# A change to a kernel

A Trainium2 kernel in raw Bass. Each change is traced through the code before it is run; then its result is given, and at the end why.

## The kernel

This version passes the check below. Parts that the changes do not touch are left out, as marked.

~~~python
from contextlib import ExitStack
import concourse.bass as bass
from concourse import mybir
F32 = mybir.dt.float32
F32R = mybir.dt.float32r
F16 = mybir.dt.float16
I32 = mybir.dt.int32
U32 = mybir.dt.uint32
ALU = mybir.AluOpType
ACT = mybir.ActivationFunctionType
AX_X = mybir.AxisListType.X
P = 128
D = 256
KH = D // P
N = 6250
NE = 8
HD = 32
TILES = -(-N // P)
LAST_ROWS = N - (TILES - 1) * P
SUPER = 2
STEPS = -(-TILES // SUPER)
E = 106250
J = 18
SEG = J * P
MAX_EXTRA = -(-E // SEG) - 1
# ... lines 26 to 28 left out
TABLE_SCALE = 2048.0
LN_EPS = 1e-5
NORM_EPS = 1e-6
LB = 8
LBATCHES = (TILES - 1) // LB
# ... lines 34 to 40 left out
        self.sem, self.per = sem, per
    def wait(self, eng, step, k):
        value = step * self.per + k
        if isinstance(value, int) and value <= 0:
            return
        eng.wait_ge(self.sem, value)
class Chain:
    def __init__(self, sem, per):
        self.sem, self.per, self.step, self.k = sem, per, 0, 0
    def begin(self, step):
        self.step, self.k = step, 0
# ... lines 52 to 54 left out
    def wait(self, eng):
        eng.wait_ge(self.sem, self.step * self.per + self.k)
def rows_of(tile):
    return LAST_ROWS if isinstance(tile, int) and tile == TILES - 1 else P
def tiles_of(step):
    return TILES - SUPER * step if isinstance(step, int) and step == STEPS - 1 else SUPER
def gps_layer(nc, x_d, src_d, dst_d, w, out_d):
    with ExitStack() as ctx:
        def sb(name, shape, dt=F32):
            return ctx.enter_context(nc.sbuf_tensor(name, shape, dt))
        def sem(name):
            return ctx.enter_context(nc.semaphore(name))
        xn_d = nc.dram_tensor("xn_scratch", [N, D], F32).ap()
        table_d = nc.dram_tensor("table_scratch", [N, 2 * D], F16).ap()
        ctl_d = nc.dram_tensor("control_scratch", [TILES, 2], I32).ap()
        rest_d = nc.dram_tensor("rest_scratch", [TILES * P, D], F32).ap()
# ... lines 71 to 74 left out
        kvwo = sb("kvwo", [P, 2, KH, D], F32R)
# ... lines 76 to 78 left out
        wo = sb("wo", [P, KH, D])
        stage_w = sb("stage_w", [P, 2, 2 * KH, D])
# ... lines 81 to 86 left out
        bg1 = sb("bg1", [P, KH])
# ... lines 88 to 93 stand in the diff
        dst_stage = sb("dst_stage", [P, 2, J], I32)
# ... lines 95 to 98 left out
        ident = sb("ident", [P, P])
        headmask = sb("headmask", [P, P])
        ones = sb("ones", [P, P])
        control = sb("control", [1, TILES, 2], I32)
        most = sb("most", [1, 1], I32)
        area = sb("area", [P, 7168])
        lx = area[:, 0:4096].rearrange("p (b t c) -> p b t c", b=2, t=LB)
        tokT = sb("tokT", [P, 2, 2, KH, 2 * P], F32R)
        lxn = [v.rearrange("p (t c) -> p t c", t=LB) for v in
               (area[:, 4096:6144], onehot[:, :, :, :].rearrange("p u j c -> p (u j c)")[:, 0:2 * LB * D].bitcast(F32))]
        def two(n, k=512):
# ... lines 110 to 118 stand in the diff
        kb = two(512).rearrange("p (u c) -> p u c", u=2)
        kr = two(1024).rearrange("p (u c) -> p u c", u=2)
        kf = two(1536).rearrange("p (u c) -> p u c", u=2)
        kvm = two(2048, KH * P).rearrange("p (k c) -> p k c", k=KH)
        kvmT = two(2304, KH * P).rearrange("p (k c) -> p k c", k=KH)
# ... lines 124 to 139 left out
        lnm = sb("lnm", [P, 2, LB])
# ... lines 141 to 147 stand in the diff
        hT = sb("hT", [P, 2, KH, 2 * P], F32R)
# ... lines 149 to 166 left out
        prec = sb("prec", [P, SUPER])
        wtop = sb("wtop", [P, SUPER, 2])
# ... lines 169 to 181 stand in the diff
        s_row = [sem("chunk_rows0"), sem("chunk_rows1")]
# ... lines 183 to 189 left out
        s_kf, s_kva, s_kv1 = sem("k_features"), sem("kv_accumulated"), sem("v_ones")
        s_kvx, s_kvy = sem("kvwo_vector"), sem("kvwo_tensor")
        s_kvz = sem("kvwo_scalar")
# ... lines 193 to 196 left out
        s_table = sem("table_complete")
        s_xidx, s_xdst, s_xbase = sem("rest_indices"), sem("rest_dst"), sem("rest_loaded")
        s_xhot, s_xsum, s_xadd, s_xout = sem("rest_onehot"), sem("rest_summed"), sem("rest_added"), sem("rest_stored")
        s_xchain = sem("rest_chain")
        s_xgath = [sem(f"rest_gathered{j}") for j in range(J)]
        s_wrs = sem("router_weights_split")
        s_gate = sem("gate_passed")
        def count(name, per):
            return Count(sem(name), per)
# ... lines 206 to 218 stand in the diff
        c_ln, c_tok, c_acc = count("ln2_scales", 1), count("tokens_normed", 1), count("acc_started", 1)
        c_tk, c_khi, c_klo = count("tokT_in_psum", 1), count("tokT_hi", 1), count("tokT_lo", 1)
# ... lines 221 to 226 left out
        def rows(s):
            return P if tiles_of(s) == SUPER else LAST_ROWS
        def super_rows(dram, s):
            if tiles_of(s) == 1:
                return dram[s * SUPER * P:N, :]
            return dram[bass.ds(s * (SUPER * P), SUPER * P), :].rearrange("(t p) c -> p t c", p=P)
        def super_buf(buf, s):
            return buf[0:LAST_ROWS, 0, :] if tiles_of(s) == 1 else buf
        def cut(buf, s):
            return buf[0:rows(s), 0:tiles_of(s)]
        def tokens(buf, s):
# ... lines 238 to 277 stand in the diff
            with eng.Fori(1, TILES // 2) as r:
# ... lines 279 to 287 left out
        weights = [([w["wk"], w["wv"]], "kv"), ([w["wq"], w["wg1"]], "q1"), ([w["wg2"]], "g2")]
        weights += [([w["we1"][e], w["we2"][e]], e) for e in range(NE)]
        PIECES = [0]
        for sources, _ in weights:
            PIECES.append(PIECES[-1] + len(sources))
        def parts(n, part):
            key = weights[n][1]
            if key == "kv":
                dst = [wkv[:, part, :, 0:D], wkv[:, part, :, D:2 * D]]
            elif key == "q1":
                dst = [wq[:, part], wg1[:, part]]
            elif key == "g2":
                dst = [wg2[:, part]]
# ... lines 301 to 306 stand in the diff
        @block.sync
        def _(sp):
# ... lines 309 to 312 left out
            def load_x(b):
                if b >= 2:
                    sp.wait_ge(s_lxn, b - 1)
                to = lx[:, b % 2] if b < LBATCHES else lx[0:LAST_ROWS, b % 2, 0, :]
                sp.dma_start(to, batch(x_d, b)).then_inc(s_lx[b % 2], 16)
# ... lines 318 to 326 stand in the diff
            sp.dma_start(d_cur, dst_d[0:P * CHUNKS].rearrange("(p c) -> p c", p=P)).then_inc(s_dst, 16)
            sp.dma_start(d_next, dst_d[1:P * CHUNKS + 1].rearrange("(p c) -> p c", p=P)).then_inc(s_dst, 16)
            sp.dma_start(d_last, w["last_dst"].broadcast_to([TILES, CHUNKS])).then_inc(s_dst, 16)
            load_w(1)
            sp.dma_start(wo[:, :, :], w["wo"].rearrange("(k p) n -> p k n", p=P)).then_inc(s_wo, 16)
            for b in range(LBATCHES + 1):
# ... lines 333 to 338 left out
                sp.wait_ge(s_llo, b + 1)
# ... lines 340 to 347 stand in the diff
                    sp.wait_ge(s_ctlo, 16)
# ... lines 349 to 351 left out
            sp.sem_inc(s_table, 1)
            sp.wait_ge(s_most, 1)
# ... lines 354 to 359 left out
            with sp.If(extra > 0):
                with sp.Fori(0, TILES) as tile:
                    sp.dma_start(rest_d[bass.ds(tile * P, P), :], bout2[:, :]).then_inc(s_xout, 16)
                    sp.wait_ge(s_xout, 16)
                    sp.sem_clear(s_xout)
                with sp.Fori(0, extra) as k:
                    with sp.Fori(0, TILES) as tile:
# ... lines 367 to 376 stand in the diff
                start = start_of(tile)
                if not (isinstance(r, int) and r == 0):
# ... lines 379 to 386 left out
        def _(pool):
# ... lines 388 to 405 left out
            for b in range(P // HD):
# ... lines 407 to 413 stand in the diff
                if n == 1:
# ... lines 415 to 447 left out
        def _(act):
            act.dma_start(bkv[:, 0, :], w["bk"].broadcast_to([P, D])).then_inc(s_bias, 16)
            act.dma_start(bkv[:, 1, :], w["bv"].broadcast_to([P, D])).then_inc(s_bias, 16)
            act.dma_start(bout[:, :], w["bg2"].broadcast_to([P, D])).then_inc(s_bias, 16)
            act.dma_start(bout2[:, :], w["bo"].broadcast_to([P, D])).then_inc(s_bias, 16)
            act.dma_start(bq[:, :], w["bq"]).then_inc(s_bias, 16)
            act.dma_start(bg1[:, :], w["bg1"]).then_inc(s_bias, 16)
            act.dma_start(be1[:, :, :], w["be1"]).then_inc(s_bias, 16)
# ... lines 456 to 461 stand in the diff
                act.wait_ge(s_lrs, b + 1)
                if b >= 2:
                    act.wait_ge(s_lout[b % 2], 32 * (b // 2))
                for t in range(nt):
                    last = act.activation(lxn[b % 2][0:r, t, :], lx[0:r, b % 2, t, :], ACT.Identity,
                                          bias=lnm[0:r, b % 2, t:t + 1], scale=lrs[0:r, b % 2, t:t + 1])
                last.then_inc(s_lxn, 1)
# ... lines 469 to 478 stand in the diff
                wait_tile(act, s_mt, j - 1)
                src = xn_d[j * P:j * P + rows_of(j), :] if isinstance(j, int) else xn_d[bass.ds(j * P, P), :]
                act.dma_start(mxn[0:rows_of(j), u, :], src).then_inc(s_mxn[u], 16)
            def split_mix(j, u):
                r = rows_of(j)
                act.wait_ge(s_mt, j + 1)
                wait_tile(act, s_kvp, j - 1)
                act.activation(mxT[:, u, 0, :, 0:r], halves(ps_mt[u])[:, :, 0:r], ACT.Copy).then_inc(s_mhi, 1)
            def mix_tile(j, u):
# ... lines 488 to 493 left out
                wait_tile(act, s_kf, j - 1)
# ... lines 495 to 515 stand in the diff
                    for half in range(KH):
                        last = act.activation(tokens(gact[:, i % 2], s)[:, half], tokens(halves(ps_l1[i % 2]), s)[:, half],
# ... lines 518 to 525 left out
                elif key == "combT":
                    c_ct.wait(act, s, 1)
                    n = SUPER * P if tiles_of(s) == SUPER else LAST_ROWS
                    act.activation(combT[:, 0:n], ps_g[2][0:NE, 0:n], ACT.Copy).then_inc(c_ctc.sem, 1)
                elif key == "trans":
                    c_x1.wait(act, s, 0)
                    act.dma_start(super_buf(xs, s), super_rows(x_d, s)).then_inc(c_xs.sem, 16)
                    c_tx.wait(act, s, 1)
                    c_q.wait(act, s, 0)
# ... lines 535 to 544 stand in the diff
                    last.then_inc(c_qneg.sem, 1)
                    c_qneg.wait(act, s, 1)
                    act.activation(tokens(ex, s), tokens(ex, s), ACT.Exp, scale=-1.0).then_inc(c_qexp.sem, 1)
                elif key == "gin1":
                    c_w1.wait(act, s, 1)
                    c_rlo.wait(act, s, 0)
                    for half in range(KH):
                        last = act.activation(tokens(rT, s)[:, half], tokens(halves(ps_g[0]), s)[:, half], ACT.Relu,
                                              bias=bg1[:, half:half + 1])
                    last.then_inc(c_r.sem, 1)
# ... lines 555 to 573 stand in the diff
                    for t in range(tiles_of(s)):
                        last = act.activation(tok[0:rows(s), t, :], acc[0:rows(s), v, t, :], ACT.Identity,
                                              bias=gnm[0:rows(s), t:t + 1], scale=gy[0:rows(s), t:t + 1])
# ... lines 577 to 579 left out
                    act.activation(tokens(tokT[:, v, 0], s), tokens(halves(ps_g[0]), s), ACT.Copy).then_inc(c_khi.sem, 1)
                elif key == "router":
                    c_top.wait(act, s, 1)
                    for t in range(tiles_of(s)):
# ... lines 584 to 589 stand in the diff
            act.dma_start(super_rows(out_d, last), super_buf(acc[:, last % 2], last)).then_inc(c_out.sem, 16)
            act.wait_ge(c_out.sem, 16 * STEPS)
        @block.tensor
        def _(pe):
            pe.wait_ge(s_const, 9 + P // HD)
# ... lines 595 to 613 left out
            def transposes_mix(j, u):
                r = rows_of(j)
                if isinstance(j, int):
                    pe.wait_ge(s_mxn[u], 16 * (j // 2 + 1))
                else:
                    pe.wait_ge(s_mxn[u], j * 8 + (16 - 8 * u))
                wait_tile(pe, s_mlo, j - 1)
                for k in range(KH):
                    last = pe.transpose(halves(ps_mt[u])[:, k, 0:r], mxn[0:r, u, k * P:(k + 1) * P], ident[0:r, 0:r])
                last.then_inc(s_mt, 1)
# ... lines 624 to 635 left out
            def accumulate_mix(j, u):
                r = rows_of(j)
                pe.wait_ge(s_kf, j + 1)
                pe.wait_ge(s_kb, 2 * j + 2)
                for k in range(KH):
                    last = pe.matmul(ps_kva[k][:, 0:P + 1], kf[0:r, u, k * P:(k + 1) * P], vf[0:r, u, k, 0:P + 1],
                                     start=isinstance(j, int) and j == 0, stop=isinstance(j, int) and j == TILES - 1,
                                     skip_group_check=True)
                last.then_inc(s_kva, 1)
            def mix_tile(j, u):
                if not beyond(j + 1):
                    transposes_mix(j + 1, 1 - u)
# ... lines 648 to 669 stand in the diff
# ... lines 670 to 687 left out
            def transposes(bank_, src, s):
                r = rows(s)
                for t in range(tiles_of(s)):
                    for k in range(KH):
                        last = pe.transpose(halves(bank_)[:, k, t * P:t * P + r], src[0:r, t, k * P:(k + 1) * P],
                                            ident[0:r, 0:r])
                return last
            def stage(key, s, i, v):
# ... lines 696 to 721 left out
                elif key == "trans":
                    c_xn2.wait(pe, s, 16)
                    c_khi.wait(pe, s, 0)
                    c_klo.wait(pe, s, 0)
# ... lines 726 to 732 stand in the diff
                    c_accb.wait(pe, s, 0)
                    product_T(ps_g[2], wq, xT, s).then_inc(c_q.sem, 1)
                elif key == "gin1":
                    c_hhi.wait(pe, s, 1)
                    c_hlo.wait(pe, s, 1)
# ... lines 738 to 747 stand in the diff
# ... lines 748 to 752 left out
                elif key == "tokT":
                    c_tok.wait(pe, s, 1)
                    c_r.wait(pe, s, 1)
                    transposes(ps_g[0], tok, s).then_inc(c_tk.sem, 1)
# ... lines 757 to 763 stand in the diff
                        for wp, ap in PASSES:
                            for k in range(KH):
                                last = pe.matmul(ps_g[1][0:r, t * NE:(t + 1) * NE], tokT[:, v, ap, k, t * P:t * P + r],
                                                 wr[:, wp, k, :], start=n == 0, stop=n == len(PASSES) * KH - 1,
                                                 skip_group_check=True)
                                n += 1
                    last.then_inc(c_lg.sem, 1)
                elif key == "agg" and i < tiles_of(s):
                    c_h.wait(pe, s, i)
# ... lines 773 to 778 stand in the diff
# ... lines 779 to 790 left out
            def small_values():
                dve.wait_ge(s_bias, 160)
                dve.tensor_tensor(bout[:, :], bout[:, :], bout2[:, :], ALU.add).then_inc(s_bprep, 1)
                dve.wait_ge(s_bprep, 1)
# ... lines 795 to 801 stand in the diff
# ... lines 802 to 880 left out
            dve.wait_ge(s_wrs, 1)
            dve.tensor_tensor(wr[:, 1], wr_f[:, :, :], wr[:, 0].bitcast(F32), ALU.subtract).then_inc(s_wrs, 1)
            def relative(u, tile):
                return dve.tensor_scalar(dst_rel[:, u, :], dst_stage[:, u, :],
                                         tile_base[:, tile:tile + 1] if isinstance(tile, int) else tile_base[:, bass.ds(tile, 1)],
                                         None, ALU.subtract)
# ... lines 887 to 895 stand in the diff
                    with dve.Fori(0, TILES) as tile:
                        dve.wait_ge(s_xdst, 16)
                        dve.sem_clear(s_xdst)
                        relative(0, tile).then_inc(s_xchain, 1)
                        dve.wait_ge(s_xchain, 1)
                        onehots(0).then_inc(s_xhot, 1)
                        dve.wait_ge(s_xsum, 1)
# ... lines 903 to 912 stand in the diff
                dve.tensor_tensor(mxT[:, u, 1, :, 0:r], halves(ps_mt[u])[:, :, 0:r], mxT[:, u, 0, :, 0:r].bitcast(F32),
                                  ALU.subtract).then_inc(s_mlo, 1)
            def mix_tile(j, u):
# ... lines 916 to 919 left out
                wait_tile(dve, s_kva, j - 1)
                dve.tensor_tensor(kb[0:r, u, :], ps_kvp[u][0:r, 0:D], bkv[0:r, 0, :], ALU.add).then_inc(s_kb, 1)
                dve.tensor_tensor(vf[0:r, u, :, 0:P], halves(ps_kvp[u])[0:r, 1, :].rearrange("p (k c) -> p k c", k=KH),
                                  bkv[0:r, 1, :].rearrange("p (k c) -> p k c", k=KH), ALU.add).then_inc(s_kb, 1)
# ... lines 924 to 943 stand in the diff
            def lo_part(parts_, whole, s):
                return dve.tensor_tensor(tokens(parts_[:, 1], s), tokens(whole, s), tokens(parts_[:, 0], s).bitcast(F32), ALU.subtract)
            def stage(key, s, i, v):
                r, nt = rows(s), tiles_of(s)
                if key == "hot" and i < nt:
# ... lines 949 to 952 left out
# ... lines 953 to 971 stand in the diff
                elif key == "l2":
# ... lines 973 to 979 left out
                elif key == "bias2":
                    c_b2.wait(dve, s, 1)
                    c_acc.wait(dve, s, 1)
                    dve.tensor_tensor(cut(acc[:, v], s), cut(halves(ps_g[2]), s), cut(acc[:, v], s), ALU.add).then_inc(c_accb.sem, 1)
                elif key == "trans":
# ... lines 985 to 991 stand in the diff
                        last = dve.scalar_tensor_tensor(out=tokens(qf, s)[:, half], in0=tokens(halves(ps_g[2]), s)[:, half],
                                                        scalar=bq1[:, half:half + 1], in1=tokens(ex, s)[:, half],
                                                        op0=ALU.add, op1=ALU.max)
                    last.then_inc(c_qf.sem, 1)
                elif key == "gin1":
# ... lines 997 to 1007 stand in the diff
# ... lines 1008 to 1010 left out
                    dve.tensor_tensor(cut(xs, s), cut(xs, s), bout[0:r, :].rearrange("p (o c) -> p o c", o=1).broadcast_to([r, nt, D]),
                                      ALU.add).then_inc(c_xb.sem, 1)
# ... lines 1013 to 1035 left out
                elif key == "router":
# ... lines 1037 to 1066 left out
                    for n, pick in enumerate((pick0, pick1)):
                        inc(dve.tensor_tensor(pick[0:r, 0:nt, :], pick[0:r, 0:nt, :],
                                              wtop[0:r, 0:nt, n:n + 1].broadcast_to([r, nt, NE]), ALU.mult))
                    wait()
# ... lines 1071 to 1076 stand in the diff
           L0_ffn_w2, L0_ffn_b2):
# ... lines 1078 to 1104 left out
~~~

## The check

Each version is built for the chip and then run in the instruction-level simulator with its race detector on. The run must end, and the outputs must be finite and agree with the reference within bounds. A version can fail by a data race, a semaphore race, a deadlock, NaN or inf, wrong values, a read of memory that it has not written, or a refusal by the build. The simulator fills memory that was never written with NaN and refuses most reads of bytes that still belong to an earlier tile.

## Change 1, to the kernel above

~~~diff
--- before.py
+++ after.py
@@ -88,6 +88,7 @@
         be1 = sb("be1", [P, NE, KH])
         be2 = sb("be2", [NE, D])
         eps1 = sb("eps1", [P, 1])
+        own_scale = sb("own_scale", [P, 1])
         ring = sb("ring", [P, 2, J, 2 * D], F16)
         onehot = sb("onehot", [P, 2, J, P], F16)
         idx_stage = sb("idx_stage", [P, 2, J], I32)
@@ -110,9 +111,9 @@
             return area[:, n:n + k]
         def view(n):
             return two(n).rearrange("p (t c) -> p t c", t=2)
-        xs, xn2, xe, h = view(0), view(512), view(1024), view(1536)
-        rT, ex, qf, nrm = view(2048), view(2560), view(3072), view(3584)
-        qs, tok = view(4096), view(4608)
+        rT, ex, qf, tok, qs = view(0), view(512), view(1024), view(1536), view(2048)
+        h = [view(2560), view(3072)]
+        xa, xn2, xs = view(3584), view(4096), view(4608)
         acc = two(5120, 1024).rearrange("p (u t c) -> p u t c", u=2, t=2)
         gact = two(6144, 1024).rearrange("p (u t c) -> p u t c", u=2, t=2)
         mxn = two(0).rearrange("p (u c) -> p u c", u=2)
@@ -141,7 +142,7 @@
         cs = sb("cs", [P, 16])
         ctl_i = sb("ctl_i", [P, 2], I32)
         row_i = sb("row_i", [P, 2], I32)
-        ksm = sb("ksm", [P, KH, P])
+        ksm = sb("ksm", [P, KH, P // HD])
         ksum = sb("ksum", [P, KH])
         xT = sb("xT", [P, 2, KH, 2 * P], F32R)
         mxT = xT[:, :, :, :].rearrange("p a k c -> p (a k c)").rearrange("p (u a k c) -> p u a k c", u=2, a=2, k=KH)
@@ -169,13 +170,15 @@
         pick0 = sb("pick0", [P, SUPER, NE])
         pick1 = sb("pick1", [P, SUPER, NE])
         wr_f = sb("wr_f", [P, KH, NE])
+        n8 = sb("n8", [P, SUPER, KH, P // HD])
+        rn8 = sb("rn8", [P, SUPER, KH, P // HD])
         comb = sb("comb", [P, 2, SUPER, NE])
         combT = sb("combT", [NE, 2 * P])
         bank = [ctx.enter_context(nc.psum_tensor(f"bank{i}", [P, 512], F32)) for i in range(8)]
         ps_l1, ps_l2, ps_agg, ps_g = bank[0:2], bank[2:4], bank[4], bank[5:8]
         ps_kvp, ps_kva, ps_mt = bank[0:2], bank[2:4], bank[5:7]
         s_bias, s_wload, s_wo = sem("bias_loaded"), [sem("weights_loaded0"), sem("weights_loaded1")], sem("wo_loaded")
-        s_whi, s_wlo = sem("weight_hi"), sem("weight_lo")
+        s_whi, s_wlo, s_wlo2 = sem("weight_hi"), sem("weight_lo"), sem("weight_lo_late")
         s_const, s_bprep = sem("constants"), sem("biases_prepared")
         s_dst, s_ctlchain, s_viol = sem("dst_loaded"), sem("control_chain"), sem("violations_summed")
         s_ctlo, s_ctl, s_most = sem("control_stored"), sem("control_loaded"), sem("control_complete")
@@ -206,13 +209,14 @@
         c_rel, c_hot = count("dst_relative", 2), count("onehot_ready", 2)
         c_rest, c_xr = count("rest_reloaded", 16), count("rest_joined", 1)
         c_xs, c_xn2 = count("x_loaded", 16), count("xn_loaded", 16)
-        c_xe, c_agg, c_h = count("xn_scaled", 1), count("segment_summed", 2), count("h_ready", 2)
+        c_xa, c_agg, c_h = count("own_xn_loaded", 16), count("segment_summed", 2), count("h_ready", 2)
         c_hp = count("h_first_part", 2)
         c_tx, c_th = count("xT_in_psum", 1), count("hT_in_psum", 1)
         c_xhi, c_xlo = count("xT_hi", 1), count("xT_lo", 1)
         c_hhi, c_hlo = count("hT_hi", 1), count("hT_lo", 1)
         c_q, c_qneg, c_qexp, c_qf = count("q_product", 1), count("q_negative", 1), count("q_exp", 1), count("q_features", 1)
         c_w1, c_r, c_rhi, c_rlo = count("gin1_product", 1), count("gin1_relu", 1), count("gin1_hi", 1), count("gin1_lo", 1)
+        c_nx, c_nt = count("reciprocals_spread", 1), count("reciprocals_transposed", 1)
         c_n, c_ne, c_nr, c_qs = count("norm_product", 1), count("norm_eps", 1), count("norm_reciprocal", 1), count("q_normed", 1)
         c_qhi, c_qlo = count("q_hi", 1), count("q_lo", 1)
         c_o, c_xb, c_x1 = count("layer_product", 1), count("x_plus_bias", 1), count("residual1", 1)
@@ -238,40 +242,60 @@
             return buf[:, :, 0:(SUPER * P if tiles_of(s) == SUPER else LAST_ROWS)]
         def halves(b):
             return b[:, :].rearrange("p (t c) -> p t c", t=2)
-        ORDER = ["hot 0", "l1 0", "combT", "l1 1", "store", "bias2", "trans", "loadxn", "l1 2", "l2 0",
-                 "q", "l1 3", "l2 1", "gin1", "l1 4", "l2 2", "norm", "hot 1", "agg 0", "l1 5", "l2 3",
+        ORDER = ["hot 0", "l1 0", "combT", "l1 1", "store", "bias2", "trans", "loadxn", "loadxa", "l1 2", "l2 0",
+                 "q", "l1 3", "l2 1", "gin1", "l1 4", "l2 2", "norm", "hot 1", "agg 0", "l1 5", "l2 3", "norm2",
                  "out", "l1 6", "l2 4", "agg 1", "l1 7", "l2 5", "tokT", "l2 6", "router", "l2 7"]
-        STAGE = {"hot": "a", "agg": "a", "loadxn": "a", "l1": "m", "l2": "m", "combT": "m", "bias2": "m",
-                 "store": "m", "trans": "g", "q": "g", "gin1": "g", "norm": "g", "out": "g", "tokT": "g",
-                 "router": "g"}
+        STAGE = {"hot": "a", "agg": "a", "loadxa": "a", "l1": "m", "l2": "m", "combT": "m", "bias2": "m",
+                 "store": "m", "loadxn": "p", "trans": "g", "q": "g", "gin1": "g", "norm": "g", "norm2": "g",
+                 "out": "g", "tokT": "g", "router": "g"}
+        AHEAD = {"a": 2, "p": 1, "g": 0, "m": -1}
         LOOP_FROM = 2
-        TURNS = (STEPS - 1 - 2 - LOOP_FROM) // 2
+        TURNS = (STEPS - 1 - AHEAD["a"] - LOOP_FROM) // 2
         def main_program(eng, stage_fn):
-            def step(a, g, m, u):
+            def step(n, u):
                 for name in ORDER:
                     key, *arg = name.split()
-                    s = {"a": a, "g": g, "m": m}[STAGE[key]]
-                    if s is not None:
-                        stage_fn(key, s, int(arg[0]) if arg else None, 1 - u if STAGE[key] == "g" else u)
-            def alone(n):
-                step(*(n - k if 0 <= n - k < STEPS else None for k in range(3)), n % 2)
-            for n in range(LOOP_FROM + 2):
-                alone(n)
+                    ahead = AHEAD[STAGE[key]]
+                    s = n + ahead
+                    if not (isinstance(n, int) and not 0 <= s < STEPS):
+                        stage_fn(key, s, int(arg[0]) if arg else None, (u + ahead) % 2)
+            for n in range(LOOP_FROM):
+                step(n, n % 2)
             with eng.Fori(0, TURNS) as turn:
                 for b in range(2):
-                    step(*(turn * 2 + (LOOP_FROM + b + k) for k in (2, 1, 0)), b)
-            for n in range(LOOP_FROM + 2 + 2 * TURNS, STEPS + 2):
-                alone(n)
+                    step(turn * 2 + (LOOP_FROM + b), b)
+            for n in range(LOOP_FROM + 2 * TURNS, STEPS + 1):
+                step(n, n % 2)
+        EARLY_W = 7
+        BESIDE = {1: ("w", EARLY_W), 3: ("w", EARLY_W + 1), 5: ("w", EARLY_W + 2), 7: ("w", EARLY_W + 3),
+                  11: ("a", 0, 0), 21: ("a", 0, 1), 31: ("a", 1, 0), 41: ("a", 1, 1)}
         MIX_AHEAD = 3
-        MIX_TURNS = (TILES - 1 - MIX_AHEAD) // 2
-        def mix_program(eng, tile_fn):
-            tile_fn(0, 0)
-            tile_fn(1, 1)
-            with eng.Fori(1, MIX_TURNS) as turn:
-                tile_fn(turn * 2, 0)
-                tile_fn(turn * 2 + 1, 1)
-            for j in range(2 * MIX_TURNS, TILES):
-                tile_fn(j, j % 2)
+        MIX_LOOP = 8
+        def mix_program(eng, tile_fn, weight_fn, stage_fn):
+            def hook(j):
+                if j in BESIDE:
+                    kind, *arg = BESIDE[j]
+                    if kind == "w":
+                        weight_fn(*arg)
+                    else:
+                        s, i = arg
+                        if i == 0:
+                            stage_fn("loadxa", s, None, s % 2)
+                        stage_fn("hot", s, i, s % 2)
+                        stage_fn("agg", s, i, s % 2)
+            end = (TILES - 1 - MIX_AHEAD) // 2 * 2
+            j = 0
+            while j < TILES:
+                stop = min([t + 1 for t in BESIDE if t >= j] + [end])
+                if MIX_LOOP <= j < end and stop - j >= 4:
+                    with eng.Fori(j // 2, stop // 2) as turn:
+                        tile_fn(turn * 2, 0)
+                        tile_fn(turn * 2 + 1, 1)
+                    j = stop
+                else:
+                    tile_fn(j, j % 2)
+                    j += 1
+                hook(j - 1)
         def pair_program(eng, tile_fn):
             for u in range(2):
                 tile_fn(u, 0, u)
@@ -301,6 +325,9 @@
             else:
                 dst = [we1[:, part, key], we2[:, part, key]]
             return [(d, stage_w[:, n % 2, i * KH:(i + 1) * KH, :]) for i, d in enumerate(dst)]
+        def staged(n):
+            return [(source.rearrange("(k p) n -> p k n", p=P), stage_w[:, n % 2, i * KH:(i + 1) * KH, :])
+                    for i, source in enumerate(weights[n][0])]
         def loaded_pieces(n):
             return sum(PIECES[i + 1] - PIECES[i] for i in range(n % 2, n + 1, 2))
         block = ctx.enter_context(nc.Block())
@@ -318,9 +345,8 @@
             def load_w(n):
                 if n >= 2:
                     sp.wait_ge(s_wlo, PIECES[n - 1])
-                for i, source in enumerate(weights[n][0]):
-                    sp.dma_start(stage_w[:, n % 2, i * KH:(i + 1) * KH, :],
-                                 source.rearrange("(k p) n -> p k n", p=P)).then_inc(s_wload[n % 2], 16)
+                for source, to in staged(n):
+                    sp.dma_start(to, source).then_inc(s_wload[n % 2], 16)
             load_x(0)
             load_w(0)
             load_x(1)
@@ -340,8 +366,7 @@
                 rows16 = ltab[0:LAST_ROWS, b % 2, 0].rearrange("p h c -> p (h c)") if last else \
                     ltab[:, b % 2].rearrange("p t h c -> p t (h c)")
                 sp.dma_start(batch(table_d, b), rows16).then_inc(s_lout[b % 2], 16)
-                for n in range(2 * b + 2, min(2 * b + 4, len(weights))):
-                    load_w(n)
+                load_w(b + 2)
                 if b == 3:
                     sp.wait_ge(s_ctlchain, CTL_CHAIN)
                     sp.dma_start(ctl_d, ctl_i[0:TILES, :]).then_inc(s_ctlo, 16)
@@ -367,10 +392,10 @@
                         start = start_of(tile)
                         sp.dma_start(idx_stage[:, 0, :], segment(src_d, start + (k * SEG + SEG))).then_inc(s_xidx, 16)
                         sp.dma_start(dst_stage[:, 0, :], segment(dst_d, start + (k * SEG + SEG))).then_inc(s_xdst, 16)
-                        sp.dma_start(xe[:, 0, :], rest_d[bass.ds(tile * P, P), :]).then_inc(s_xbase, 16)
+                        sp.dma_start(xa[:, 0, :], rest_d[bass.ds(tile * P, P), :]).then_inc(s_xbase, 16)
                         sp.wait_ge(s_xadd, 1)
                         sp.sem_clear(s_xadd)
-                        sp.dma_start(rest_d[bass.ds(tile * P, P), :], xe[:, 0, :]).then_inc(s_xout, 16)
+                        sp.dma_start(rest_d[bass.ds(tile * P, P), :], xa[:, 0, :]).then_inc(s_xout, 16)
                         sp.wait_ge(s_xout, 16)
                         sp.sem_clear(s_xout)
             def indices(tile, r, u):
@@ -407,7 +432,7 @@
                 pool.wait_ge(s_const, 9 + b)
                 pool.memset(headmask[b * HD:(b + 1) * HD, b * HD:(b + 1) * HD], 1.0).then_inc(s_const, 1)
             pool.wait_ge(s_const, 9 + P // HD)
-            for n in range(len(weights)):
+            for n in range(EARLY_W):
                 pool.wait_ge(s_whi, PIECES[n + 1])
                 for (lo, whole), (hi, _) in zip(parts(n, 1), parts(n, 0)):
                     pool.tensor_tensor(out=lo, in0=whole, in1=hi.bitcast(F32), op=ALU.subtract).then_inc(s_wlo, 1)
@@ -456,6 +481,16 @@
             act.dma_start(be2[:, :], w["be2"]).then_inc(s_bias, 16)
             act.dma_start(eps1[:, :], w["eps"].broadcast_to([P, 1])).then_inc(s_bias, 16)
             act.dma_start(wr_f[:, :, :], w["wr"]).then_inc(s_bias, 16)
+            def weight_hi(n):
+                act.wait_ge(s_wload[n % 2], 16 * loaded_pieces(n))
+                for hi, whole in parts(n, 0):
+                    act.activation(hi, whole, ACT.Copy).then_inc(s_whi, 1)
+            def weight_beside(n):
+                weight_hi(n)
+                if EARLY_W < n < len(weights) - 1:
+                    act.wait_ge(s_wlo2, PIECES[n] - PIECES[EARLY_W])
+                    for source, to in staged(n + 1):
+                        act.dma_start(to, source).then_inc(s_wload[(n + 1) % 2], 16)
             for b in range(LBATCHES + 1):
                 nt = LB if b < LBATCHES else 1
                 r = P if b < LBATCHES else LAST_ROWS
@@ -469,10 +504,8 @@
                 act.wait_ge(s_lxn, b + 1)
                 act.activation(ltab[0:r, b % 2, 0:nt, 0, :], lxn[b % 2][0:r, 0:nt, :], ACT.Copy,
                                scale=TABLE_SCALE).then_inc(s_lhi, 1)
-                for n in range(2 * b, min(2 * b + 2, len(weights))):
-                    act.wait_ge(s_wload[n % 2], 16 * loaded_pieces(n))
-                    for hi, whole in parts(n, 0):
-                        act.activation(hi, whole, ACT.Copy).then_inc(s_whi, 1)
+                if b < EARLY_W:
+                    weight_hi(b)
             act.wait_ge(s_bias, 160)
             act.activation(wr[:, 0], wr_f[:, :, :], ACT.Copy).then_inc(s_wrs, 1)
             def load_mix(j, u):
@@ -495,21 +528,16 @@
                 act.activation(kr[0:r, u, :], kb[0:r, u, :], ACT.Relu, scale=-1.0).then_inc(s_kr, 1)
                 act.wait_ge(s_kr, j + 1)
                 act.activation(kr[0:r, u, :], kr[0:r, u, :], ACT.Exp, scale=-1.0).then_inc(s_ke, 1)
-            act.wait_ge(s_table, 1)
-            act.wait_ge(s_most, 1)
-            act_extra = act.value_load(most[0:1, 0:1], min_val=0, max_val=MAX_EXTRA)
-            load_mix(0, 0)
-            load_mix(1, 1)
-            split_mix(0, 0)
-            load_mix(2, 0)
-            mix_program(act, mix_tile)
-            act.wait_ge(s_kvy, 2)
-            act.activation(kvwo[:, 0, :, :], halves(ps_g[1]), ACT.Copy).then_inc(s_kvz, 1)
             def stage(key, s, i, v):
                 if key == "loadxn":
                     c_tx.wait(act, s, 0)
-                    c_xe.wait(act, s, 0)
                     act.dma_start(super_buf(xn2, s), super_rows(xn_d, s)).then_inc(c_xn2.sem, 16)
+                elif key == "loadxa":
+                    c_h.wait(act, s, 0)
+                    act.dma_start(super_buf(xa, s), super_rows(xn_d, s)).then_inc(c_xa.sem, 16)
+                    with act.If(act_extra > 0):
+                        c_th.wait(act, s, -1)
+                        act.dma_start(super_buf(h[v], s), super_rows(rest_d, s)).then_inc(c_rest.sem, 16)
                 elif key == "l1":
                     c_l1.wait(act, s, i + 1)
                     c_glo.wait(act, s, i - 1)
@@ -535,10 +563,11 @@
                     act.activation(tokens(xT[:, 0], s), tokens(halves(ps_g[0]), s), ACT.Copy).then_inc(c_xhi.sem, 1)
                     c_th.wait(act, s, 1)
                     c_w1.wait(act, s, 0)
-                    act.activation(tokens(hT[:, 0], s), tokens(halves(ps_g[1]), s), ACT.Copy).then_inc(c_hhi.sem, 1)
+                    act.activation(tokens(hT[:, 0], s), tokens(halves(ps_g[1]), s), ACT.Copy,
+                                   scale=1.0 / TABLE_SCALE).then_inc(c_hhi.sem, 1)
                 elif key == "q":
                     c_q.wait(act, s, 1)
-                    c_qf.wait(act, s, 0)
+                    c_nt.wait(act, s, 0)
                     for half in range(KH):
                         last = act.activation(tokens(ex, s)[:, half], tokens(halves(ps_g[2]), s)[:, half], ACT.Relu,
                                               bias=nbq[:, half:half + 1], scale=-1.0)
@@ -555,19 +584,14 @@
                     c_r.wait(act, s, 1)
                     c_o.wait(act, s, 0)
                     act.activation(tokens(rTs[:, 0], s), tokens(rT, s), ACT.Copy).then_inc(c_rhi.sem, 1)
-                elif key == "norm":
-                    c_n.wait(act, s, 1)
-                    c_qs.wait(act, s, 0)
-                    act.activation(tokens(nrm, s), tokens(halves(ps_g[1]), s), ACT.Copy, bias=NORM_EPS).then_inc(c_ne.sem, 1)
+                elif key == "norm2":
+                    c_nr.wait(act, s, 1)
+                    r, nt = rows(s), tiles_of(s)
+                    act.activation(ex[0:r, 0:nt].rearrange("p t (h c) -> p (t h) c", c=HD),
+                                   rn8[0:r, 0:nt].rearrange("p t k h -> p (t k h)").rearrange("p (h o) -> p h o", o=1).broadcast_to(
+                                       [r, nt * D // HD, HD]), ACT.Copy).then_inc(c_nx.sem, 1)
                     c_qs.wait(act, s, 1)
                     act.activation(tokens(qTs[:, 0], s), tokens(qs, s), ACT.Copy).then_inc(c_qhi.sem, 1)
-                elif key == "agg" and i == 0:
-                    c_xn2.wait(act, s, 16)
-                    c_h.wait(act, s, 0)
-                    act.activation(cut(xe, s), cut(xn2, s), ACT.Copy, scale=eps1[0:rows(s), 0:1]).then_inc(c_xe.sem, 1)
-                    with act.If(act_extra > 0):
-                        c_th.wait(act, s, 0)
-                        act.dma_start(super_buf(h, s), super_rows(rest_d, s)).then_inc(c_rest.sem, 16)
                 elif key == "tokT":
                     c_ln.wait(act, s, 1)
                     c_acc.wait(act, s, 0)
@@ -584,6 +608,17 @@
                         last = act.activation(etop[0:rows(s), t, :], top[0:rows(s), t, :], ACT.Exp,
                                               bias=ntop[0:rows(s), t:t + 1], accum_out=esum[0:rows(s), t:t + 1])
                     last.then_inc(c_et.sem, 1)
+            act.wait_ge(s_table, 1)
+            act.wait_ge(s_most, 1)
+            act_extra = act.value_load(most[0:1, 0:1], min_val=0, max_val=MAX_EXTRA)
+            load_mix(0, 0)
+            load_mix(1, 1)
+            split_mix(0, 0)
+            load_mix(2, 0)
+            stage("loadxn", 0, None, 0)
+            mix_program(act, mix_tile, weight_beside, stage)
+            act.wait_ge(s_kvy, 2)
+            act.activation(kvwo[:, 0, :, :], halves(ps_g[1]), ACT.Copy).then_inc(s_kvz, 1)
             main_program(act, stage)
             last = STEPS - 1
             c_add.wait(act, last, NE)
@@ -648,22 +683,6 @@
                 project_mix(j, u)
                 if not (isinstance(j, int) and j == 0):
                     accumulate_mix(j - 1, 1 - u)
-            pe.wait_ge(s_wlo, PIECES[1])
-            pe.wait_ge(s_kv1, 2)
-            transposes_mix(0, 0)
-            mix_program(pe, mix_tile)
-            accumulate_mix(TILES - 1, (TILES - 1) % 2)
-            pe.wait_ge(s_kvx, 3)
-            for k in range(KH):
-                last = pe.transpose(ps_g[0][:, k * P:(k + 1) * P], kvm[:, k, :], ident[:, :])
-            last.then_inc(s_kvy, 1)
-            pe.wait_ge(s_kvx, 4)
-            pe.wait_ge(s_wo, 16)
-            for k in range(KH):
-                last = pe.matmul(halves(ps_g[1])[:, k, :], kvmT[:, k, :], wo[:, k, :], start=True, stop=True)
-            last.then_inc(s_kvy, 1)
-            pe.wait_ge(s_wlo, PIECES[-1])
-            pe.wait_ge(s_wrs, 2)
             def product_T(bank_, weight, act_parts, s):
                 for half in range(KH):
                     n = 0
@@ -726,7 +745,7 @@
                     transposes(ps_g[0], xn2, s).then_inc(c_tx.sem, 1)
                     c_h.wait(pe, s, tiles_of(s))
                     c_top.wait(pe, s, 0)
-                    transposes(ps_g[1], h, s).then_inc(c_th.sem, 1)
+                    transposes(ps_g[1], h[v], s).then_inc(c_th.sem, 1)
                 elif key == "q":
                     c_xhi.wait(pe, s, 1)
                     c_xlo.wait(pe, s, 1)
@@ -738,10 +757,18 @@
                     product_T(ps_g[0], wg1, hT, s).then_inc(c_w1.sem, 1)
                 elif key == "norm":
                     c_qf.wait(pe, s, 1)
-                    for k in range(KH):
-                        last = pe.matmul(tokens(halves(ps_g[1]), s)[:, k], ksm[:, k, :], tokens(qf, s)[:, k],
-                                         start=True, stop=True, skip_group_check=True)
+                    c_hhi.wait(pe, s, 1)
+                    c_hlo.wait(pe, s, 1)
+                    r = rows(s)
+                    for t in range(tiles_of(s)):
+                        for k in range(KH):
+                            c = (t * KH + k) * (P // HD)
+                            last = pe.matmul(ps_g[1][0:r, c:c + P // HD], qf[:, k, t * P:t * P + r], ksm[:, k, :],
+                                             start=True, stop=True, skip_group_check=True)
                     last.then_inc(c_n.sem, 1)
+                elif key == "norm2":
+                    c_nx.wait(pe, s, 1)
+                    transposes(ps_g[1], ex, s).then_inc(c_nt.sem, 1)
                 elif key == "out":
                     c_rhi.wait(pe, s, 1)
                     c_rlo.wait(pe, s, 1)
@@ -757,7 +784,7 @@
                 elif key == "router":
                     c_khi.wait(pe, s, 1)
                     c_klo.wait(pe, s, 1)
-                    c_ne.wait(pe, s, 1)
+                    c_qs.wait(pe, s, 1)
                     r = rows(s)
                     for t in range(tiles_of(s)):
                         n = 0
@@ -773,6 +800,24 @@
                     c_hot.wait(pe, s, i + 1)
                     pe.wait_ge(s_gath[i], s * (16 * J) + 16 * J)
                     segment_sum(i).then_inc(c_agg.sem, 1)
+            pe.wait_ge(s_wlo, PIECES[1])
+            pe.wait_ge(s_kv1, 2)
+            transposes_mix(0, 0)
+            mix_program(pe, mix_tile, lambda n: None, stage)
+            accumulate_mix(TILES - 1, (TILES - 1) % 2)
+            pe.wait_ge(s_kvx, 3)
+            for k in range(KH):
+                last = pe.transpose(ps_g[0][:, k * P:(k + 1) * P], kvm[:, k, :], ident[:, :])
+            last.then_inc(s_kvy, 1)
+            pe.wait_ge(s_kvx, 4)
+            pe.wait_ge(s_wo, 16)
+            for k in range(KH):
+                last = pe.matmul(halves(ps_g[1])[:, k, :], kvmT[:, k, :], wo[:, k, :], start=True, stop=True)
+            last.then_inc(s_kvy, 1)
+            pe.wait_ge(s_wlo, PIECES[EARLY_W])
+            pe.wait_ge(s_wlo2, PIECES[-1] - PIECES[EARLY_W])
+            pe.wait_ge(s_wrs, 2)
+            pe.wait_ge(s_kvx, 5)
             main_program(pe, stage)
         @block.vector
         def _(dve):
@@ -795,7 +840,9 @@
                 dve.memset(bout2[:, :], 0.0).then_inc(s_bprep, 1)
                 dve.tensor_scalar(nbq[:, :], bq[:, :], -1.0, None, ALU.mult).then_inc(s_bprep, 1)
                 dve.tensor_scalar(bq1[:, :], bq[:, :], 1.0, None, ALU.add).then_inc(s_bprep, 1)
-                dve.tensor_scalar(eps1[:, :], eps1[:, :], 1.0, None, ALU.add).then_inc(s_bprep, 1)
+                dve.tensor_scalar(eps1[:, :], eps1[:, :], 1.0, TABLE_SCALE, ALU.add, ALU.mult).then_inc(s_bprep, 1)
+                dve.wait_ge(s_bprep, 5)
+                dve.tensor_copy(own_scale[:, :], eps1[:, :]).then_inc(s_bprep, 1)
             chain = [0]
             def l_inc(ins):
                 ins.then_inc(s_lchain, 1)
@@ -887,9 +934,8 @@
             def onehots(u):
                 return dve.tensor_tensor(onehot[:, u], iota_h[:, :].rearrange("p (o c) -> p o c", o=1).broadcast_to([P, J, P]),
                                          dst_rel[:, u, :].rearrange("p (c o) -> p c o", o=1).broadcast_to([P, J, P]), ALU.is_equal)
-            def add_sum(to, base, part, r):
-                return dve.scalar_tensor_tensor(out=to, in0=ps_agg[0:r, part * D:(part + 1) * D], scalar=1.0 / TABLE_SCALE,
-                                                in1=base, op0=ALU.mult, op1=ALU.add)
+            def sum_part(part, r):
+                return ps_agg[0:r, part * D:(part + 1) * D]
             extra = dve.value_load(most[0:1, 0:1], min_val=0, max_val=MAX_EXTRA)
             with dve.If(extra > 0):
                 with dve.Fori(0, extra):
@@ -903,10 +949,15 @@
                         dve.sem_clear(s_xsum)
                         dve.wait_ge(s_xbase, 16)
                         dve.sem_clear(s_xbase)
-                        add_sum(xe[:, 0, :], xe[:, 0, :], 0, P).then_inc(s_xchain, 1)
+                        dve.tensor_tensor(xa[:, 0, :], sum_part(0, P), xa[:, 0, :], ALU.add).then_inc(s_xchain, 1)
                         dve.wait_ge(s_xchain, 2)
                         dve.sem_clear(s_xchain)
-                        add_sum(xe[:, 0, :], xe[:, 0, :], 1, P).then_inc(s_xadd, 1)
+                        dve.tensor_tensor(xa[:, 0, :], sum_part(1, P), xa[:, 0, :], ALU.add).then_inc(s_xadd, 1)
+                dve.memset(own_scale[:, :], 1.0).then_inc(s_bprep, 1)
+            def weight_beside(n):
+                dve.wait_ge(s_whi, PIECES[n + 1])
+                for (lo, whole), (hi, _) in zip(parts(n, 1), parts(n, 0)):
+                    dve.tensor_tensor(lo, whole, hi.bitcast(F32), ALU.subtract).then_inc(s_wlo2, 1)
             def split_mix(j, u):
                 r = rows_of(j)
                 dve.wait_ge(s_mhi, j + 1)
@@ -924,20 +975,6 @@
                 dve.wait_ge(s_ke, j + 1)
                 dve.scalar_tensor_tensor(out=kf[0:r, u, :], in0=kb[0:r, u, :], scalar=0.0, in1=kr[0:r, u, :],
                                          op0=ALU.max, op1=ALU.add).then_inc(s_kf, 1)
-            split_mix(0, 0)
-            mix_program(dve, mix_tile)
-            dve.wait_ge(s_kva, TILES)
-            for k in range(KH):
-                dve.tensor_tensor(kvm[:, k, :], ps_kva[k][:, 0:P], headmask[:, :], ALU.mult)
-                last = dve.tensor_copy(ksum[:, k:k + 1], ps_kva[k][:, P:P + 1])
-            last.then_inc(s_kvx, 1)
-            dve.wait_ge(s_kvx, 1)
-            for k in range(KH):
-                dve.tensor_scalar(ksm[:, k, :], headmask[:, :], ksum[:, k:k + 1], None, ALU.mult).then_inc(s_kvx, 1)
-            dve.wait_ge(s_kvy, 1)
-            dve.tensor_copy(kvmT[:, :, :], ps_g[0][:, 0:KH * P].rearrange("p (k c) -> p k c", k=KH)).then_inc(s_kvx, 1)
-            dve.wait_ge(s_kvz, 1)
-            dve.tensor_tensor(kvwo[:, 1, :, :], halves(ps_g[1]), kvwo[:, 0, :, :].bitcast(F32), ALU.subtract).then_inc(s_kvx, 1)
             gchain = Chain(s_gchain, G_CHAIN)
             def gate():
                 dve.sem_inc(s_gate, 1)
@@ -953,19 +990,21 @@
                     c_agg.wait(dve, s, i - 1)
                     onehots(i).then_inc(c_hot.sem, 1)
                 elif key == "agg" and i < nt:
-                    c_xe.wait(dve, s, 1)
+                    c_xa.wait(dve, s, 16)
                     if i == 0:
                         gate()
                         with dve.If(extra > 0):
                             c_rest.wait(dve, s, 16)
-                            dve.tensor_tensor(cut(xe, s), cut(xe, s), cut(h, s), ALU.add).then_inc(c_xr.sem, 1)
+                            dve.scalar_tensor_tensor(out=cut(xa, s), in0=cut(xa, s), scalar=eps1[0:r, 0:1], in1=cut(h[v], s),
+                                                     op0=ALU.mult, op1=ALU.add).then_inc(c_xr.sem, 1)
                             c_xr.wait(dve, s, 1)
                             gate()
-                    c_th.wait(dve, s, 0)
+                    c_th.wait(dve, s, -1)
                     c_agg.wait(dve, s, i + 1)
-                    add_sum(h[0:r, i, :], xe[0:r, i, :], 0, r).then_inc(c_hp.sem, 1)
+                    dve.scalar_tensor_tensor(out=h[v][0:r, i, :], in0=xa[0:r, i, :], scalar=own_scale[0:r, 0:1],
+                                             in1=sum_part(0, r), op0=ALU.mult, op1=ALU.add).then_inc(c_hp.sem, 1)
                     c_hp.wait(dve, s, i + 1)
-                    add_sum(h[0:r, i, :], h[0:r, i, :], 1, r).then_inc(c_h.sem, 1)
+                    dve.tensor_tensor(h[v][0:r, i, :], sum_part(1, r), h[v][0:r, i, :], ALU.add).then_inc(c_h.sem, 1)
                 elif key == "l1":
                     c_ghi.wait(dve, s, i + 1)
                     lo_part(gT[:, i % 2], gact[:, i % 2], s).then_inc(c_glo.sem, 1)
@@ -985,7 +1024,9 @@
                     c_xhi.wait(dve, s, 1)
                     lo_part(xT, halves(ps_g[0]), s).then_inc(c_xlo.sem, 1)
                     c_hhi.wait(dve, s, 1)
-                    lo_part(hT, halves(ps_g[1]), s).then_inc(c_hlo.sem, 1)
+                    dve.scalar_tensor_tensor(out=tokens(hT[:, 1], s), in0=tokens(halves(ps_g[1]), s), scalar=1.0 / TABLE_SCALE,
+                                             in1=tokens(hT[:, 0], s).bitcast(F32), op0=ALU.mult,
+                                             op1=ALU.subtract).then_inc(c_hlo.sem, 1)
                 elif key == "q":
                     c_qexp.wait(dve, s, 1)
                     for half in range(KH):
@@ -997,11 +1038,16 @@
                     c_rhi.wait(dve, s, 1)
                     lo_part(rTs, rT, s).then_inc(c_rlo.sem, 1)
                 elif key == "norm":
+                    c_n.wait(dve, s, 1)
+                    dve.tensor_scalar(n8[0:r, 0:nt], ps_g[1][0:r, 0:nt * D // HD].rearrange("p (t k h) -> p t k h", t=nt, k=KH),
+                                      NORM_EPS, None, ALU.add).then_inc(c_ne.sem, 1)
                     c_ne.wait(dve, s, 1)
-                    dve.reciprocal(tokens(nrm, s), tokens(nrm, s)).then_inc(c_nr.sem, 1)
-                    c_nr.wait(dve, s, 1)
+                    c_nx.wait(dve, s, 0)
+                    dve.reciprocal(rn8[0:r, 0:nt], n8[0:r, 0:nt]).then_inc(c_nr.sem, 1)
+                elif key == "norm2":
+                    c_nt.wait(dve, s, 1)
                     c_qhi.wait(dve, s, 0)
-                    dve.tensor_tensor(tokens(qs, s), tokens(qf, s), tokens(nrm, s), ALU.mult).then_inc(c_qs.sem, 1)
+                    dve.tensor_tensor(tokens(qs, s), tokens(halves(ps_g[1]), s), tokens(qf, s), ALU.mult).then_inc(c_qs.sem, 1)
                     c_qhi.wait(dve, s, 1)
                     lo_part(qTs, qs, s).then_inc(c_qlo.sem, 1)
                 elif key == "out":
@@ -1071,6 +1117,20 @@
                     c_ct.wait(dve, s, -1)
                     dve.tensor_tensor(comb[0:r, v, 0:nt, :], pick0[0:r, 0:nt, :], pick1[0:r, 0:nt, :], ALU.add).then_inc(c_comb.sem, 1)
                     assert nt < SUPER or gchain.k == G_CHAIN, gchain.k
+            split_mix(0, 0)
+            mix_program(dve, mix_tile, weight_beside, stage)
+            dve.wait_ge(s_kva, TILES)
+            for k in range(KH):
+                dve.tensor_tensor(kvm[:, k, :], ps_kva[k][:, 0:P], headmask[:, :], ALU.mult)
+                last = dve.tensor_copy(ksum[:, k:k + 1], ps_kva[k][:, P:P + 1])
+            last.then_inc(s_kvx, 1)
+            dve.wait_ge(s_kvx, 1)
+            for k in range(KH):
+                dve.tensor_scalar(ksm[:, k, :], headmask[:, ::HD], ksum[:, k:k + 1], None, ALU.mult).then_inc(s_kvx, 1)
+            dve.wait_ge(s_kvy, 1)
+            dve.tensor_copy(kvmT[:, :, :], ps_g[0][:, 0:KH * P].rearrange("p (k c) -> p k c", k=KH)).then_inc(s_kvx, 1)
+            dve.wait_ge(s_kvz, 1)
+            dve.tensor_tensor(kvwo[:, 1, :, :], halves(ps_g[1]), kvwo[:, 0, :, :].bitcast(F32), ALU.subtract).then_inc(s_kvx, 1)
             main_program(dve, stage)
 def kernel(x, src, dst, edge_attr_16, L0_gnn_W1, L0_gnn_b1, L0_gnn_W2, L0_gnn_b2, L0_gnn_eps, L0_mix_wq, L0_mix_bq,
            L0_mix_wk, L0_mix_bk, L0_mix_wv, L0_mix_bv, L0_mix_wo, L0_mix_bo, L0_ffn_router_w, L0_ffn_w1, L0_ffn_b1,
~~~

### Trace

1. Hunks in diff order.
 - `own_scale` [P,1] is new.
 - The `area` views move, and `h` becomes two buffers; `xe` and `nrm` go, `xa` comes.
 - `ksm` shrinks to 4 columns per half; `n8`, `rn8` are new.
 - Semaphores `s_wlo2`, `c_xa`, `c_nx`, `c_nt` are added.
 - `ORDER`, `STAGE`, `AHEAD`, `main_program` and `mix_program` are rewritten.
 - `staged`, `load_w(b + 2)`, `EARLY_W = 7` and `weight_beside` rework weight splitting.
 - The extra pass uses `xa`.
 - ScalarE, TensorE and VectorE stages change for loadxa, norm, norm2, agg and the hT scaling; kvwo blocks move behind the stage definitions.

2. Area. The printed mix views, including `kvmT`, occupy words 0 to 2560. `h` is 2560–3584, `xa` 3584–4096, `xn2` 4096–4608, `xs` 4608–5120, `acc` from 5120. Does early `loadxn` of step 0 hit `lxn[0]` (4096–6144)? It comes after `act.wait_ge(s_table, 1)`. `load_mix` already reads `xn_d` and overwrites `lx` behind that wait; ScalarE reuses an `lxn` slot only after `s_lout` counts its two stores. The exact waits before `sp.sem_inc(s_table, 1)` are left out. `loadxa` of step 0 follows mix tile 11, behind VectorE work that follows its extra pass. Main's `rT`, `ex`, `tok`, `qs` overlay mix views, but follow TensorE's main start, which waits `s_kvx` 5.

3. Weights. There are 11 entries; `PIECES` is 0,2,4,5,7,9,11,13,15,17,19,21. `LBATCHES` is 6, so b is 0..6 and sync loads n = 2..8. `load_w(8)` waits `s_wlo` 13, which Pool reaches after n=6. ScalarE performs `weight_hi(6)` in b=6 without needing that load, so no cycle.

4. Late weights. At j=1 ScalarE waits `s_wload[1]` 128 and raises `s_whi` to 15; VectorE subtracts and `s_wlo2` becomes 2. At j=3, n=8: `s_wload[0]` 144, then `s_wlo2` ≥ 2, then load 9 into stage 1. At j=5, n=9: `s_wload[1]` 160, `s_wlo2` ≥ 4, then load 10 into stage 0. At j=7, n=10 loads nothing. Can sync and ScalarE increments on one semaphore mix? No: ScalarE waited for the full sync count before issuing its own. The final TensorE waits are 13 and 21−13 = 8, both reached.

5. Mix loop. `end` = 44. Tiles 0–7 run singly with hooks at 1, 3, 5, 7. Then `Fori(4, 6)` covers 8–11, `Fori(6, 11)` 12–21, `Fori(11, 16)` 22–31, `Fori(16, 21)` 32–41; 42–48 run singly. Tile 41 loads tile 44, inside the range. Each hook follows its own tile. Parity is kept, since every loop starts even.

6. Main loop. `TURNS` = (25−1−2−2)//2 = 10. Steps 0, 1 are unrolled, 2..21 loop, 22..25 unrolled. The a-step peaks at 23 in the loop, so the short step 24 is always a Python integer. Hooks supply a-steps 0 and 1 and the preamble p-step 0; n=0 begins at a=2, p=1, g=0. `(u + ahead) % 2` equals s % 2 for all four classes.

7. Buffer reuse. `loadxa` waits `c_h` ≥ 2s: all adds of step s−1 finished reading `xa`. `h[v]` waits `c_th` ≥ s−1, which means the transposes of step s−2 finished, exactly the previous user of that half. `loadxn` for n+1 waits `c_tx` ≥ n+1, produced earlier in the same step by trans. At a=2, `c_h` ≥ 4 was met inside mix. No wait points forward.

8. Early agg shares `ps_agg` (bank 4) with nothing in mix, which uses banks 0–3, 5, 6. TensorE waits `c_hot`, `s_gath` and `c_h.wait(pe, s, i)`, so the previous sums were read before overwrite. Could the gathers depend on the end of mix? Pool and sync run their own streams; the Pool lines are left out, and the printed ones show no such wait.

9. Scaling. `eps1` becomes (1+eps)·2048; `own_scale` copies it after `s_bprep` 5. The copy has no direct wait before agg, but later VectorE increments are observed by ScalarE and TensorE and return through mix waits; the Trainium skill describes VectorE's queue as strict FIFO. `h` is then 2048 times the wanted value. The hi copy uses `scale=1.0 / TABLE_SCALE`, the lo part the same factor, so they agree. Each VectorE add has one PSUM tensor input, as the Trainium skill's PSUM page requires.

10. Norm. `headmask[:, ::HD]` takes columns 0, 32, 64, 96, giving one column per head. The output for (t,k) is columns (t·2+k)·4 onward, at most 16, all four start flags set with no accumulation, so clearing bits over the bank harms no sum. The data stays. `n8` adds eps, the reciprocal fills `rn8`, and the ScalarE broadcast writes `ex` as (t h) c with 8 heads of 32. Transposing returns channel-major rows matching `qf`. For step 24, rows are 106 and nt is 1, and all written ranges equal the read ranges.

11. Norm hazards. Is bank 6 overwritten early? TensorE norm waits `c_hhi`, `c_hlo`; norm2's transposes follow `c_nx`, hence `c_nr`, hence the VectorE read; router waits `c_qs`. Does `ex` lose data `qf` still needs? `c_nr` follows `c_n`, which follows `c_qf`. The next q waits `c_nt`. `rn8` is guarded by `c_nx.wait(dve, s, 0)`. The handshake ScalarE nx → TensorE nt → VectorE qs → ScalarE qhi goes in one direction.

12. kvwo. `s_kvx` counts 1, then 3 after two `ksm` writes, 4 for `kvmT`, 5 for `kvwo`; the new TensorE wait at 5 protects bank 6 now that `c_h` for steps 0 and 1 comes earlier. That closes the hazard the move would open.

13. The extra branch: ScalarE loads `rest_d` and `xa` with no printed wait on sync's last store, but the order against sync there turns on left-out lines, and the branch needs `extra > 0`.

14. Weighing: counts, parities and bank reuse agree. The riskiest new access is TensorE's first transpose of `h[v]` into `ps_g[1]` at main start, closed by `pe.wait_ge(s_kvx, 5)`. The remaining doubt is in left-out waits. A pass is forecast.

Verdict before the run: it passes the check (chance of passing: 77 in 100).

### Result

The version passed the check.

## Why change 1 passed

A near version failed with a data race:

~~~text
PsumBankConflict: PSUM bank conflict (core 0): Activation READ(bank6) and the earlier PE WRITE(bank6) both use PSUM bank 6, partitions 0-31, and nothing orders them: the earlier instruction is PE instruction #575 and engine Activation is only synchronized with PE instructions through #567.
Prior Instruction I-2782 :  PE Matmult out=[dt.float32@bank6_set+384:[[512, 128], [1, 128]]] in=[dt.float32@ident_set:[[128, 128], [1, 128]], dt.float32@area_set+2944:[[7168, 128], [1, 128]]] start_tensor_calc=True stop_tensor_calc=True is_transpose=True tile_size=(128, 128) tile_position=(0, 0)  update:S[hT_in_psum]++1
[cut]
~~~

From that version to this one:

~~~diff
--- before.py
+++ after.py
@@ -818,4 +818,5 @@
             pe.wait_ge(s_wlo2, PIECES[-1] - PIECES[EARLY_W])
             pe.wait_ge(s_wrs, 2)
+            pe.wait_ge(s_kvx, 5)
             main_program(pe, stage)
         @block.vector
~~~

The risk was bank 6. `ps_g = bank[5:8]`, so `ps_g[1]` is bank 6. TensorE puts the kvwo product there, ScalarE reads it with `act.activation(kvwo[:, 0, :, :], halves(ps_g[1]), ACT.Copy)`, and VectorE reads it to form `kvwo[:, 1, :, :]`. Before the change, VectorE produced the first `c_h` only in the main program, after that second read, so `c_h.wait(pe, s, tiles_of(s))` also protected the bank. Now `stage_fn("agg", s, i, s % 2)` raises `c_h` for steps 0 and 1 inside the mix, and that protection is gone.

`pe.wait_ge(s_kvx, 5)` restores it. The fifth increment sits on the VectorE subtraction, which itself waits `s_kvz` from the ScalarE copy, so both readers are finished.

The near version lacks only this line. Its message names PE #575, which updates `hT_in_psum`, reads area word 2944 (2560 + 384, the last block of `h[0]`) and writes bank 6. Activation was synchronized only through #567. The eight instructions from #568 to #575 match four transposes of `xn2` and four of `h[0]`. The Activation read is cut off; it is likely the kvwo copy, since the hT copy waits `c_th`. The rule is the message's, unordered accesses to one bank, and the Trainium skill's PSUM page makes such a collision a hardware error.

The trace in hindsight. The forecast was right. Step 12 decided it: it counts `s_kvx` as 1, 3, 4, 5 and says the wait at 5 "protects bank 6 now that `c_h` for steps 0 and 1 comes earlier"; step 14 names the very transposes in the near version's message. The recount gives the same piece totals, `s_wload` values 128, 144 and 160, `end` 44, `TURNS` 10 and 106 last rows. Steps 2, 8 and 13 rest partly on left-out lines. The pass settles steps 2 and 8 for the simulator. It settles step 13 only if the run's inputs gave `extra > 0`, which is not shown.

To carry over. When a change moves a semaphore's producer to an earlier phase, check which buffers or PSUM banks its waiters were also protecting through the old program order, and look for an explicit wait on the last reader of each.
